# Starting the expert feed-forward steps one trip earlier inside the cross-attention loop

A Trainium2 kernel in raw Bass, reviewed for correctness before it was run.

## The reference

~~~python
import numpy as np
import jax
import jax.numpy as jnp
def _softmax(x, axis=-1):
    return jax.nn.softmax(x, axis=axis)
def _gelu(x):
    return jax.nn.gelu(x, approximate=True)
def _silu(x):
    return jax.nn.silu(x)
def _sigmoid(x):
    return jax.nn.sigmoid(x)
def _layernorm(x, axis=-1, eps=1e-05):
    m = jnp.mean(x, axis=axis, keepdims=True)
    v = jnp.var(x, axis=axis, keepdims=True)
    return (x - m) / jnp.sqrt(v + eps)
def _scatter_add(tgt, idx, src, axis=0):
    return tgt.at[idx].add(src)
def _segment_sum(src, seg, n):
    return jax.ops.segment_sum(src, seg, n)
kernel_name = 'mk_decoder_preln_d1_seqx_r8_230709'
def setup_inputs(seed: int=0):
    np.random.seed(seed)
    _w = jnp.asarray
    def _rec_inputs():
        import jax
        import jax.numpy as jnp
        _rk = jax.random.key(seed)
        x = -0.0002928 + 1 * jax.random.normal(jax.random.fold_in(_rk, 1), (2, 256, 128), jnp.float32)
        _lenS = 256 - jax.random.randint(jax.random.fold_in(_rk, 7), (2,), 0, max(1, 256 // 4) + 1, jnp.int32)
        _lenS2 = 512 - jax.random.randint(jax.random.fold_in(_rk, 8), (2,), 0, max(1, 512 // 4) + 1, jnp.int32)
        _ctx_1024P = jax.random.normal(jax.random.fold_in(_rk, 11), (2, 16, 128), jnp.float32)
        _ctx_1024c = jax.random.dirichlet(jax.random.fold_in(_rk, 511), 0.3 * jnp.ones((16,), jnp.float32), (2, 512))
        _ctx_1024t = jnp.einsum('bsk,bkd->bsd', _ctx_1024c, _ctx_1024P)
        _ctx_1024t = _ctx_1024t * jax.lax.rsqrt(jnp.mean(jnp.square(_ctx_1024t)) + 1e-12) * 0.953939
        ctx_1024 = -1.39393e-06 + 0.999914 * (_ctx_1024t + 0.3 * jax.random.normal(jax.random.fold_in(_rk, 611), (2, 512, 128), jnp.float32))
        _validS = jnp.arange(256)[None, :] < _lenS[:, None]
        _validS2 = jnp.arange(512)[None, :] < _lenS2[:, None]
        _causal = jnp.tril(jnp.ones((256, 256), dtype=bool))
        mask_1x1xSxS2_ik1 = jnp.where(jnp.broadcast_to(_validS2[0:1, None, None, :], (1, 1, 256, 512)), 1, 0).astype(jnp.int32)
        return (x, ctx_1024, mask_1x1xSxS2_ik1)
    x, ctx_1024, mask_1x1xSxS2_ik1 = _rec_inputs()
    def _L0_attn_setup():
        import jax, jax.numpy as jnp
        import numpy as np
        NUM_HEADS = 16
        HIDDEN = 128
        ATTN_DIM = 64
        HEAD_OUT = 64
        OUT_DIM = 128
        BATCH, SEQ = (2, 256)
        def _split_heads(y, h):
            b, s, _ = y.shape
            return y.reshape(b, s, h, -1).transpose(0, 2, 1, 3)
        key = jax.random.key(seed)
        ks = jax.random.split(key, 9)
        s_in = 1.0 / np.sqrt(HIDDEN)
        s_o = 1.0 / np.sqrt(NUM_HEADS * HEAD_OUT)
        return {'x': jax.random.normal(ks[0], (BATCH, SEQ, HIDDEN), dtype=jnp.float32), 'Wq': jax.random.uniform(ks[1], (HIDDEN, NUM_HEADS * ATTN_DIM), jnp.float32, -s_in, s_in), 'bq': jax.random.uniform(ks[2], (NUM_HEADS * ATTN_DIM,), jnp.float32, -s_in, s_in), 'Wk': jax.random.uniform(ks[3], (HIDDEN, NUM_HEADS * ATTN_DIM), jnp.float32, -s_in, s_in), 'bk': jax.random.uniform(ks[4], (NUM_HEADS * ATTN_DIM,), jnp.float32, -s_in, s_in), 'Wv': jax.random.uniform(ks[5], (HIDDEN, NUM_HEADS * HEAD_OUT), jnp.float32, -s_in, s_in), 'bv': jax.random.uniform(ks[6], (HIDDEN, NUM_HEADS * HEAD_OUT)[1:], jnp.float32, -s_in, s_in), 'Wo': jax.random.uniform(ks[7], (NUM_HEADS * HEAD_OUT, OUT_DIM), jnp.float32, -s_o, s_o), 'bo': jax.random.uniform(ks[8], (OUT_DIM,), jnp.float32, -s_o, s_o)}
    _L0_attn_all = _L0_attn_setup()
    _L0_attn_in = {k: v for k, v in _L0_attn_all.items() if k in ('Wq', 'bq', 'Wk', 'bk', 'Wv', 'bv', 'Wo', 'bo')}
    del _L0_attn_all
    def _L0_xattn_setup():
        import jax, jax.numpy as jnp
        import numpy as np
        B, S, D, H = (2, 256, 128, 16)
        HD = D // H
        key = jax.random.key(seed)
        ks = jax.random.split(key, 8)
        s = 0.02
        return {'Q': jax.random.normal(ks[0], (B, S, D), jnp.float32), 'K': jax.random.normal(ks[1], (B, S, D), jnp.float32), 'V': jax.random.normal(ks[2], (B, S, D), jnp.float32), 'mask': jax.random.randint(ks[3], (1, 1, S, S), 0, 2, jnp.int32), 'Wq': jax.random.normal(ks[4], (D, D), jnp.float32) * s, 'bq': jnp.zeros((D,), jnp.float32), 'Wk': jax.random.normal(ks[5], (D, D), jnp.float32) * s, 'bk': jnp.zeros((D,), jnp.float32), 'Wv': jax.random.normal(ks[6], (D, D), jnp.float32) * s, 'bv': jnp.zeros((D,), jnp.float32), 'Wo': jax.random.normal(ks[7], (D, D), jnp.float32) * s, 'bo': jnp.zeros((D,), jnp.float32)}
    _L0_xattn_all = _L0_xattn_setup()
    _L0_xattn_in = {k: v for k, v in _L0_xattn_all.items() if k in ('Wq', 'bq', 'Wk', 'bk', 'Wv', 'bv', 'Wo', 'bo')}
    del _L0_xattn_all
    def _L0_ffn_setup():
        import jax, jax.numpy as jnp
        import numpy as np
        B, S, H = (4, 256, 128)
        D = 256
        E = 8
        K = 2
        key = jax.random.key(seed)
        ks = jax.random.split(key, 8)
        w = lambda k, shape: jax.random.normal(k, shape, jnp.float32) * 0.02
        return {'hidden_states': jax.random.normal(ks[0], (B, S, H), jnp.float32), 'gate_w': w(ks[1], (H, E)), 'w_gate': w(ks[2], (E, H, D)), 'w_up': w(ks[3], (E, H, D)), 'w_down': w(ks[4], (E, D, H)), 'ws_gate': w(ks[5], (H, D)), 'ws_up': w(ks[6], (H, D)), 'ws_down': w(ks[7], (D, H))}
    _L0_ffn_all = _L0_ffn_setup()
    _L0_ffn_in = {k: v for k, v in _L0_ffn_all.items() if k in ('gate_w', 'w_gate', 'w_up', 'w_down', 'ws_gate', 'ws_up', 'ws_down')}
    del _L0_ffn_all
    return {'x': x, 'ctx_1024': ctx_1024, 'mask_1x1xSxS2_ik1': mask_1x1xSxS2_ik1, 'L0_attn_Wq': _L0_attn_in['Wq'], 'L0_attn_bq': _L0_attn_in['bq'], 'L0_attn_Wk': _L0_attn_in['Wk'], 'L0_attn_bk': _L0_attn_in['bk'], 'L0_attn_Wv': _L0_attn_in['Wv'], 'L0_attn_bv': _L0_attn_in['bv'], 'L0_attn_Wo': _L0_attn_in['Wo'], 'L0_attn_bo': _L0_attn_in['bo'], 'L0_xattn_Wq': _L0_xattn_in['Wq'], 'L0_xattn_bq': _L0_xattn_in['bq'], 'L0_xattn_Wk': _L0_xattn_in['Wk'], 'L0_xattn_bk': _L0_xattn_in['bk'], 'L0_xattn_Wv': _L0_xattn_in['Wv'], 'L0_xattn_bv': _L0_xattn_in['bv'], 'L0_xattn_Wo': _L0_xattn_in['Wo'], 'L0_xattn_bo': _L0_xattn_in['bo'], 'L0_ffn_gate_w': _L0_ffn_in['gate_w'], 'L0_ffn_w_gate': _L0_ffn_in['w_gate'], 'L0_ffn_w_up': _L0_ffn_in['w_up'], 'L0_ffn_w_down': _L0_ffn_in['w_down'], 'L0_ffn_ws_gate': _L0_ffn_in['ws_gate'], 'L0_ffn_ws_up': _L0_ffn_in['ws_up'], 'L0_ffn_ws_down': _L0_ffn_in['ws_down']}
def reference(x, ctx_1024, mask_1x1xSxS2_ik1, L0_attn_Wq, L0_attn_bq, L0_attn_Wk, L0_attn_bk, L0_attn_Wv, L0_attn_bv, L0_attn_Wo, L0_attn_bo, L0_xattn_Wq, L0_xattn_bq, L0_xattn_Wk, L0_xattn_bk, L0_xattn_Wv, L0_xattn_bv, L0_xattn_Wo, L0_xattn_bo, L0_ffn_gate_w, L0_ffn_w_gate, L0_ffn_w_up, L0_ffn_w_down, L0_ffn_ws_gate, L0_ffn_ws_up, L0_ffn_ws_down):
    import jax
    import jax.numpy as jnp
    def _L0_attn_ref(x, Wq, bq, Wk, bk, Wv, bv, Wo, bo):
        import jax, jax.numpy as jnp
        import numpy as np
        NUM_HEADS = 16
        HIDDEN = 128
        ATTN_DIM = 64
        HEAD_OUT = 64
        OUT_DIM = 128
        BATCH, SEQ = (2, 256)
        def _split_heads(y, h):
            b, s, _ = y.shape
            return y.reshape(b, s, h, -1).transpose(0, 2, 1, 3)
        h = NUM_HEADS
        q = _split_heads(x @ Wq + bq, h)
        k = _split_heads(x @ Wk + bk, h)
        v = _split_heads(x @ Wv + bv, h)
        scale = 1.0 / jnp.sqrt(jnp.float32(ATTN_DIM))
        pattern = jnp.einsum('bhid,bhjd->bhij', k, q) * scale
        prob = jax.nn.softmax(pattern, axis=-2)
        out = jnp.einsum('bhis,bhid->bhsd', prob, v)
        b, _, s, dv = out.shape
        concat = out.transpose(0, 2, 1, 3).reshape(b, s, h * dv)
        return concat @ Wo + bo
    def _L0_xattn_ref(Q, K, V, mask, Wq, bq, Wk, bk, Wv, bv, Wo, bo):
        import jax, jax.numpy as jnp
        import numpy as np
        B, S, D, H = (2, 256, 128, 16)
        HD = D // H
        b = Q.shape[0]
        q = (Q @ Wq + bq).reshape(b, -1, H, HD).transpose(0, 2, 1, 3)
        k = (K @ Wk + bk).reshape(b, -1, H, HD).transpose(0, 2, 1, 3)
        v = (V @ Wv + bv).reshape(b, -1, H, HD).transpose(0, 2, 1, 3)
        scale = jnp.sqrt(jnp.asarray(HD, q.dtype))
        scores = jnp.einsum('bhqd,bhkd->bhqk', q, k) / scale
        scores = jnp.where(mask == 0, -jnp.inf, scores)
        attn = jax.nn.softmax(scores, axis=-1)
        ctx = jnp.einsum('bhqk,bhkd->bhqd', attn, v)
        concat = ctx.transpose(0, 2, 1, 3).reshape(b, -1, H * HD)
        return concat @ Wo + bo
    def _L0_ffn_ref(hidden_states, gate_w, w_gate, w_up, w_down, ws_gate, ws_up, ws_down):
        import jax, jax.numpy as jnp
        import numpy as np
        B, S, H = (4, 256, 128)
        D = 256
        E = 8
        K = 2
        b, s, h = hidden_states.shape
        x = hidden_states.reshape(-1, h)
        scores = jax.nn.softmax(x @ gate_w, axis=-1)
        topk_w, topk_idx = jax.lax.top_k(scores, K)
        topk_w = topk_w / (jnp.sum(topk_w, axis=-1, keepdims=True) + 1e-20)
        onehot = jax.nn.one_hot(topk_idx, E, dtype=x.dtype)
        w_per_expert = jnp.einsum('nke,nk->ne', onehot, topk_w)
        y = jnp.zeros_like(x)
        for e in range(E):
            hid = jax.nn.silu(x @ w_gate[e]) * (x @ w_up[e])
            y = y + w_per_expert[:, e:e + 1] * (hid @ w_down[e])
        shared = jax.nn.silu(x @ ws_gate) * (x @ ws_up) @ ws_down
        return (y + shared).reshape(b, s, h)
    x = x + _L0_attn_ref(_layernorm(x, axis=-1), L0_attn_Wq, L0_attn_bq, L0_attn_Wk, L0_attn_bk, L0_attn_Wv, L0_attn_bv, L0_attn_Wo, L0_attn_bo)
    x = x + _L0_xattn_ref(_layernorm(x, axis=-1), ctx_1024, ctx_1024, mask_1x1xSxS2_ik1, L0_xattn_Wq, L0_xattn_bq, L0_xattn_Wk, L0_xattn_bk, L0_xattn_Wv, L0_xattn_bv, L0_xattn_Wo, L0_xattn_bo)
    x = x + _L0_ffn_ref(_layernorm(x, axis=-1), L0_ffn_gate_w, L0_ffn_w_gate, L0_ffn_w_up, L0_ffn_w_down, L0_ffn_ws_gate, L0_ffn_ws_up, L0_ffn_ws_down)
    return x
_drawn_inputs = setup_inputs
def setup_inputs(seed=0):
    import zlib
    import numpy as np
    out = dict(_drawn_inputs(seed))
    spreads = {'L0_xattn_bq': (0.0, 0.8),
     'L0_xattn_bk': (0.0, 0.8),
     'L0_xattn_bv': (0.0, 0.388),
     'L0_xattn_bo': (0.0, 0.1)}
    factors = {'L0_attn_Wq': 4.736,
     'L0_attn_bq': 8.0,
     'L0_attn_Wk': 4.729,
     'L0_attn_bk': 8.0,
     'L0_attn_bo': 3.016,
     'L0_xattn_Wq': 8.0,
     'L0_xattn_Wk': 8.0,
     'L0_ffn_gate_w': 8.0,
     'L0_ffn_w_gate': 8.0,
     'L0_ffn_w_up': 8.0,
     'L0_ffn_w_down': 8.0,
     'L0_ffn_ws_gate': 6.956,
     'L0_ffn_ws_up': 6.879,
     'L0_ffn_ws_down': 6.906}
    for name, (base, spread) in spreads.items():
        noise = np.random.default_rng([zlib.crc32(name.encode()), seed]).standard_normal(out[name].shape)
        drawn = base * np.exp(spread * noise) if base else spread * noise
        out[name] = jnp.asarray(drawn.astype(out[name].dtype))
    for name, factor in factors.items():
        out[name] = (out[name] * factor).astype(out[name].dtype)
    return out
~~~

## The kernel before

This version passed the check below.

Parts that the change does not touch are left out, as marked.

~~~python
from contextlib import ExitStack
import concourse.bass as bass
from concourse import mybir
F32 = mybir.dt.float32
BF16 = mybir.dt.bfloat16
F32R = mybir.dt.float32r
ALU = mybir.AluOpType
ACT = mybir.ActivationFunctionType
AX = mybir.AxisListType
P = 128
B, S, D = 2, 256, 128
C = S // P
NC_ = B * C
T = B * S
H1, HD1 = 16, 64
NP = H1 // 2
H2, HD2 = 16, 8
SK = 512
KC = SK // P
TK = B * SK
PARTS = 3
KSTACK = PARTS * PARTS * HD2
HG = 4
NG = H2 // HG
CW = P // HG
NE, FF = 8, 256
FC = FF // P
EPS = 1e-5
BIG_PARTS = ((0, 0), (0, 1), (1, 0))
MASKED = 1e30
BANK = 512
SCALE1 = 1.0 / 8.0
SCALE2 = float(HD2) ** -0.5
PT_SLOTS = 8
WARM_UP = 17
PT_BANK, O_BANK, MID_BANK = 4, 6, 7
N_SELF = B * NP
N_CROSS = B * H2
LAG_T, LAG_V = 2, 3
LAST_G = N_SELF + N_CROSS + LAG_T + 1
BETWEEN = {
    11: [("residual", 0, 0)],
    12: [("turn", 0, 0), ("turned", 0, 0), ("q", 0, 0), ("parts", 0, 0)],
    N_SELF + 3: [("residual", 1, 0)],
    N_SELF + 6: [("turn", 1, 0)],
    N_SELF + 7: [("turned", 1, 0)],
    N_SELF + 8: [("q", 1, 0)],
    N_SELF + 9: [("parts", 1, 0)],
    N_SELF + 23: [("turn_o2", 0, 0)],
    N_SELF + 24: [("turned_o2", 0, 0)],
    N_SELF + 25: [("wo2", 0, 0)],
    N_SELF + 26: [("residual2", 0, 0)],
    N_SELF + 28: [("turn2", 0, 0)],
    N_SELF + 29: [("turned2", 0, 0)],
    N_SELF + 30: [("gate", 0, 0)],
    N_SELF + 31: [("shift", 0, 0)],
    N_SELF + 32: [("gate_exp", 0, 0)],
}
VALUES2 = {}
for k in range(B * NG):
    later = {B * NG - 2: (1, 1, 2, 2), B * NG - 1: (0, 0, 0, 0)}.get(k, (1, 1, 3, 3))
    for kc in range(KC):
        VALUES2.setdefault(HG * (k + 1) + LAG_T + later[kc], []).append((k, kc))
O2_BANK = [O_BANK] * (B * NG - 1) + [MID_BANK]
O_READY = {max(n for n in VALUES2 if (k, KC - 1) in VALUES2[n]) + 1: k for k in range(B * NG)}
SPLIT_N = 5
FFN_G, FFN_EARLY = N_SELF + N_CROSS + 1, 3
LAG_D = 2
BY_POOL = 5
N_FFN = B * (NE + 1)
FFN_BETWEEN = {
    1: [("weights", 0, 0)],
    3: [("turn_o2", 1, 0), ("turned_o2", 1, 0)],
    4: [("wo2", 1, 0), ("residual2", 1, 0)],
    6: [("turn2", 1, 0), ("turned2", 1, 0)],
    7: [("gate", 1, 0)],
    8: [("shift", 1, 0), ("gate_exp", 1, 0)],
    11: [("weights", 1, 0)],
}
WO1 = {}
for p in range(NP):
    WO1.setdefault(p - p % 2 + 4, []).append((0, p))
for p in range(NP):
    WO1.setdefault(max(NP + p - p % 2 + 4, 14 + p // 2), []).append((1, p))
O1_BANK = (O_BANK, PT_BANK)
MASK_G = (4, 6)
QSETS = ((0, 4), (4, H2))
def y_bank(j, c):
    return O_BANK if j == N_FFN - 1 and c == C - 1 else 4 + j % 2
def cycle(g):
    return g % 2 == 0 and g <= N_SELF
def items():
    out = [("x_t", 0, "dve"), ("kx", 0, "act"), ("kx", 1, "act")]
    for p in range(NP):
        out += [("q", p, "dve"), ("k", p, "dve")]
        if p == 2:
            out += [("vx", 0, "act"), ("vx", 1, "act")]
    return out
ITEMS = items()
V_BANKS = ((5, 6, 7, 4), (5, 6, 7, 4))
V_ITEMS = {g: [(c, half) for c in (2 * g, 2 * g + 1) for half in (0, 1)] for g in range(NC_ // 2)}
def evacuated(j):
    engine = ITEMS[j][2]
    return engine, sum(1 for x in ITEMS[:j + 1] if x[2] == engine)
def index_of(kind, which):
    return [x[:2] for x in ITEMS].index((kind, which))
def build(nc, a, out):
    with ExitStack() as ctx:
        def sb(name, shape, dt=F32):
            return ctx.enter_context(nc.sbuf_tensor(name, shape, dt))
        def retired(name, shape, dt=F32):
            with nc.sbuf_tensor(name, shape, dt) as t:
                return t
        def part_tiles(name, count):
            return [sb(f"{name}_parts{i}", [P, FF], F32R) for i in range(count)]
        def sem(name):
            return ctx.enter_context(nc.semaphore(name))
        ps = ctx.enter_context(nc.psum_tensor("ps", [P, 8, BANK], F32))
        ident = sb("ident", [P, P])
        x_in = sb("x_in", [P, NC_, D])
        x_bo = sb("x_bo", [P, NC_, D])
        x1 = sb("x1", [P, NC_, D])
        x1_bo = x_bo
        x2 = x_in
        bo1 = sb("bo1", [P, D])
        bo2 = sb("bo2", [P, D])
        stats = sb("stats", [P, NC_, 6])
        mean_var = sb("mean_var", [P, NC_, 2])
        var_eps = sb("var_eps", [P, NC_])
        minus_half = sb("minus_half", [P, NC_])
        rstd = sb("rstd", [P, NC_])
        minus_mean = sb("minus_mean", [P, C])
        offset = sb("offset", [P, C])
        x_hat = sb("x_hat", [P, NC_, D])
        x_hat_t = sb("x_hat_t", [P, T])
        w_in1 = retired("w_in1", [P, 3, H1 * HD1])
        wg = retired("wg", [P, NE + 1, FF])
        tiles = part_tiles("w_in1", 12)
        late_tiles, tiles = tiles[:NE], tiles[NE + 1:]
        wq1, wk1, wv1 = (w_in1[:, i, :] for i in range(3))
        wo1 = sb("wo1", [P, NP, D])
        biases = sb("biases", [P, 3 * NP + 2])
        bias1 = biases[:, 0:3 * NP].rearrange("p (i n) -> p i n", i=3)
        bias2 = biases[:, 3 * NP:3 * NP + 2]
        bq1_s = sb("bq1_s", [P, NP])
        q1_high = retired("q1_high", [P, NP, T], F32R)
        q1_t = sb("q1_t", [P, NP, T])
        k1_high = retired("k1_high", [P, NP, T], F32R)
        place_k1 = sb("place_k1", [P, NP // 2, T])
        tiles += part_tiles("k1", 8)
        v1 = retired("v1", [P, NC_, H1 * HD1])
        wd = sb("wd", [P, NE + 1, FC, D])
        tiles += part_tiles("v1", 7)
        v_parts = retired("v_parts", [P, 2, H1 * HD1 + T], F32R)
        wv1_parts, xv_parts = v_parts[:, :, 0:H1 * HD1], v_parts[:, :, H1 * HD1:]
        o1_t = retired("o1_t", [P, B, NP, S])
        place_o1 = sb("place_o1", [P, NP, S])
        tiles += part_tiles("o1", 8)
        low1 = sb("low1", [P, 2, 2, C])
        sum1 = sb("sum1", [P, 2, 2, C])
        rec1 = sb("rec1", [P, 2, 2, C])
        prob1 = sb("prob1", [P, 3, 2, C * S])
        prob1_t = sb("prob1_t", [P, 2, 2, C * S])
        prob1_flat = prob1[:, :, :, :].rearrange("p a r n -> p (a r n)")
        prob1_t_flat = prob1_t[:, :, :, :].rearrange("p a r n -> p (a r n)")
        k2_parts = prob1_flat[:, PARTS * TK // 2:PARTS * TK].bitcast(BF16).rearrange("p (j t) -> p j t", j=PARTS)
        context = retired("context", [P, 3, TK])
        wu = sb("wu", [P, NE + 1, FF])
        tiles += part_tiles("context", 3)
        ctx_t, k2_t, k2_rest = (context[:, i, :] for i in range(3))
        wq2 = sb("wq2", [P, D])
        wk2 = sb("wk2", [P, D])
        wv2 = sb("wv2", [P, D])
        wo2 = sb("wo2", [P, D])
        bv2 = sb("bv2", [P, H2, HD2])
        mask_add = sb("mask_add", [P, C, SK])
        q2_t = sb("q2_t", [P, S])
        q2_rest = sb("q2_rest", [P, S])
        q2_parts = sb("q2_parts", [P, PARTS, S], BF16)
        qk1_low = retired("qk1_low", [P, B, 2, NP, S], F32R)
        k2_stack = sb("k2_stack", [KSTACK, B, H2, SK], BF16)
        qk_parts = retired("qk_parts", [P, 2, 2, H1 * HD1], F32R)
        q2_stack = sb("q2_stack", [KSTACK, H2, T], BF16)
        v2 = sb("v2", [P, B * KC, H2, CW])
        low2 = sb("low2", [P, 2, C])
        o_raw = sb("o_raw", [P, S])
        rec2 = sb("rec2", [P, C, HG])
        o2 = sb("o2", [P, NC_, D])
        o2_t = sb("o2_t", [P, S])
        mask_in = [t[:, :, :].rearrange("p c d -> p (c d)").bitcast(mybir.dt.int32) for t in (x1, o2)]
        def attn_tile(t, i):
            return t[:, 2 * i:2 * i + 2, :].rearrange("p a n -> p (a n)")
        score2 = [attn_tile(q1_t, i).rearrange("p (c k) -> p c k", c=C) for i in (0, 1)]
        prob2 = [attn_tile(*x).rearrange("p (c k) -> p c k", c=C) for x in ((q1_t, 2), (q1_t, 3), (place_k1, 0))]
        prob2_t = [attn_tile(place_k1, 1)]
        prob2_t += [prob1_flat[:, i * KC * S:(i + 1) * KC * S] for i in range(3)]
        prob2_t += [prob1_t_flat[:, i * KC * S:(i + 1) * KC * S] for i in range(2)]
        prob2_t = [x.rearrange("p (k t) -> p k t", t=S) for x in prob2_t]
        prob2_t += [place_o1[:, KC * i:KC * (i + 1), :] for i in range(2)]
        gate_w = sb("gate_w", [P, NE])
        silu = [q1_t[:, i, :] for i in (0, 1)]
        hid = [q1_t[:, i, :].rearrange("p (f t) -> p f t", f=FC) for i in (2, 3, 4)]
        y_part = [place_k1[:, 2 + i, 0:C * D].rearrange("p (c n) -> p c n", c=C) for i in (0, 1)]
        acc = place_k1[:, 0, :].rearrange("p (c n) -> p c n", c=NC_)
        y_out = place_k1[:, 1, :].rearrange("p (c n) -> p c n", c=NC_)
        tiles += part_tiles("own", 2 * (NE + 1) * 2 + 2 * B - len(tiles) - len(late_tiles))
        x_parts = [[tiles.pop() for _ in range(2)] for _ in range(B)]
        pair_of = iter([tuple(tiles[i:i + 2]) for i in range(0, len(tiles) - 1, 2)]
                       + [tuple(late_tiles[i:i + 2]) for i in range(0, len(late_tiles) - 1, 2)])
        w_parts = [[next(pair_of) for _ in range(NE + 1)] for _ in range(2)]
        rank = sb("rank", [P, NC_, NE])
        logit = sb("logit", [P, NC_, NE])
        gate_e = sb("gate_e", [P, NC_, NE])
        gate_s = sb("gate_s", [P, NC_, NE])
        pick = sb("pick", [P, NC_, NE])
        pick1 = sb("pick1", [P, NC_, NE])
        pick2 = sb("pick2", [P, NC_, NE])
        rest = sb("rest", [P, NC_, NE])
        w_e = sb("w_e", [P, NC_, NE])
        col = sb("col", [P, 6, NC_])
        k2_dram = nc.dram_tensor("k2_dram", [PARTS, D, TK], BF16, kind="Internal").ap()
        q2_dram = nc.dram_tensor("q2_dram", [B, PARTS, D, S], BF16, kind="Internal").ap()
        d_x, d_wk2, d_wv2, d_wq2 = map(sem, ("d_x", "d_wk2", "d_wv2", "d_wq2"))
        d_ctx, d_wv1, d_wo1 = map(sem, ("d_ctx", "d_wv1", "d_wo1"))
        d_qk = [[sem(f"d_w{n}1_{half}") for half in range(2)] for n in "qk"]
        d_bias, d_mask, d_bo, d_wo2, d_ffn, d_wd = map(sem, ("d_bias", "d_mask", "d_bo", "d_wo2", "d_ffn", "d_wd"))
        d_kdram, d_out = map(sem, ("d_kdram", "d_out"))
        d_kstack = [sem(f"d_kstack{b}") for b in range(B)]
        d_qdram = [sem(f"d_qdram{b}") for b in range(B)]
        d_qstack = [[sem(f"d_qstack{b}_{i}") for i in range(len(QSETS))] for b in range(B)]
        s_const, s_ident = map(sem, ("s_const", "s_ident"))
        s_dve, s_pool = map(sem, ("s_dve", "s_pool"))
        s_v = sem("s_v")
        s_vev = {0: sem("s_vev_act"), 1: sem("s_vev_dve")}
        s_item = sem("s_item")
        s_ev = {"act": sem("s_ev_act"), "dve": sem("s_ev_dve")}
        s_bq, s_whi, s_qkparts, s_xhi, s_hi1 = map(sem, ("s_bq", "s_whi", "s_qkparts", "s_xhi", "s_hi1"))
        s_var, s_rstd, s_xhat, s_xhat_ps, s_xhat_t = map(sem, ("s_var", "s_rstd", "s_xhat", "s_xhat_ps", "s_xhat_t"))
        s_kparts, s_qparts, s_maskadd = map(sem, ("s_kparts", "s_qparts", "s_maskadd"))
        s_offset = sem("s_offset")
        s_xbo, s_x1, s_x1bo, s_x2 = map(sem, ("s_xbo", "s_x1", "s_x1bo", "s_x2"))
        s_score1, s_low1, s_exp1, s_rec1, s_norm1 = map(sem, ("s_score1", "s_low1", "s_exp1", "s_rec1", "s_norm1"))
        s_turn1, s_pt1, s_pt1a, s_pv1, s_o1 = map(sem, ("s_turn1", "s_pt1", "s_pt1a", "s_pv1", "s_o1"))
        s_wo, s_q2ps, s_q2t = map(sem, ("s_wo", "s_q2ps", "s_q2t"))
        s_v2 = sem("s_v2")
        s_score2, s_low2, s_exp2 = map(sem, ("s_score2", "s_low2", "s_exp2"))
        s_turn2a, s_turn2b, s_pt2a, s_pt2b = map(sem, ("s_turn2a", "s_turn2b", "s_pt2a", "s_pt2b"))
        s_pv2, s_oraw, s_oturn, s_o2 = map(sem, ("s_pv2", "s_oraw", "s_oturn", "s_o2"))
        s_o2turn, s_o2t = map(sem, ("s_o2turn", "s_o2t"))
        s_vparts, s_wparts, s_xparts = map(sem, ("s_vparts", "s_wparts", "s_xparts"))
        s_logit, s_lshift, s_gexp, s_we = map(sem, ("s_logit", "s_lshift", "s_gexp", "s_we"))
        s_g, s_u, s_silu, s_hid, s_y, s_ypart, s_acc = map(sem, (
            "s_g", "s_u", "s_silu", "s_hid", "s_y", "s_ypart", "s_acc"))
        s_ysum = sem("s_ysum")
        def chunks(ap):
            return ap.rearrange("b (c p) d -> p (b c) d", p=P)
        block = ctx.enter_context(nc.Block())
        @block.sync
        def _(sp):
            def load(dst, src, s):
                sp.dma_start(dst, src).then_inc(s, 16)
            load(x_in[:, 0:C, :], a["x"][:, 0:C, :], d_x)
            load(wk1[:, 0:BANK], a["L0_attn_Wk"][:, 0:BANK], d_qk[1][0])
            load(ctx_t, a["ctx_1024"], d_ctx)
            load(wk2[:, :], a["L0_xattn_Wk"], d_wk2)
            load(wv2[:, :], a["L0_xattn_Wv"], d_wv2)
            load(wv1, a["L0_attn_Wv"], d_wv1)
# ... lines 268 to 438 left out
        def _(act):
# ... lines 440 to 542 left out
            for g in range(LAST_G + 2):
# ... lines 544 to 572 left out
                if n in O_READY:
# ... lines 574 to 577 left out
                    nc.scalar.copy(o_raw[:, :], ps[:, O2_BANK[k], 0:S]).then_inc(s_oraw, 1)
                if 0 <= n < N_CROSS:
                    exp2(n)
                if 0 <= n - LAG_T < N_CROSS:
                    act.wait_ge(s_turn2b, n - LAG_T + 1)
                    nc.scalar.copy(prob2_t[(n - LAG_T) % PT_SLOTS][:, 2:4, :],
                                   ps[:, PT_BANK + 1, :].rearrange("p (k t) -> p k t", k=2)).then_inc(s_pt2b, 1)
                if FFN_G <= g < FFN_G + FFN_EARLY:
                    silu_step(g - FFN_G)
            for i in range(FFN_EARLY, N_FFN):
                silu_step(i)
            out_c = chunks(out)
# ... lines 590 to 594 left out
        def _(pe):
# ... lines 596 to 815 left out
            def expert_step(i):
                if i == 0:
                    pe.wait_ge(s_low2, C * N_CROSS)
                if i < N_FFN:
                    b, k = divmod(i, NE + 1)
# ... lines 821 to 838 left out
                if i >= LAG_D:
                    j = i - LAG_D
                    e = (j % (NE + 1) - 1) % (NE + 1)
                    if j == 0:
                        pe.wait_ge(s_pt2a, N_CROSS)
                        pe.wait_ge(s_pt2b, N_CROSS)
                        pe.wait_ge(d_wd, 32)
                    pe.wait_ge(s_hid, j + 1)
# ... lines 847 to 859 left out
            for g in range(LAST_G + 1):
# ... lines 861 to 863 left out
                if cycle(g) and g < N_SELF:
                    scores1(g)
                    scores1(g + 1)
                if 1 <= n + 1 < N_CROSS:
                    scores2(n + 1)
                if g == 0:
# ... lines 870 to 878 left out
                if cycle(g) and g >= 2:
                    turn1(g - 1)
                    for what in BETWEEN.get(g, ()):
                        if what[0] == "q":
                            between(what)
                if 0 <= n - LAG_T < N_CROSS:
                    turn2(n - LAG_T)
                if cycle(g) and g >= 2:
                    values1(g - 2)
                    values1(g - 1)
                if n + 1 == 0:
                    scores2(0)
                if FFN_G <= g < FFN_G + FFN_EARLY:
                    expert_step(g - FFN_G)
                if n in O_READY:
                    turn_outputs2(O_READY[n])
                for k, kc in VALUES2.get(n, ()):
                    values2(k, kc)
            for i in range(FFN_EARLY, N_FFN + LAG_D):
                expert_step(i)
        @block.vector
        def _(dve):
# ... lines 901 to 1090 left out
            for g in range(LAST_G + 1):
# ... lines 1092 to 1121 left out
                if n == 0:
                    dve.wait_ge(s_maskadd, C)
                if 0 <= n < N_CROSS:
                    low_scores2(n)
                if g == N_SELF:
# ... lines 1127 to 1129 left out
                if not (cycle(g) and g < N_SELF):
                    for what in BETWEEN.get(g, ()):
                        between(what)
                if 0 <= n - LAG_T < N_CROSS:
                    dve.wait_ge(s_turn2a, n - LAG_T + 1)
                    nc.vector.tensor_copy(prob2_t[(n - LAG_T) % PT_SLOTS][:, 0:2, :],
                                          ps[:, PT_BANK, :].rearrange("p (k t) -> p k t", k=2)).then_inc(s_pt2a, 1)
                if n in O_READY:
# ... lines 1138 to 1142 left out
                    nc.vector.tensor_tensor(
                        o2[:, b * C:(b + 1) * C, hg * HG * HD2:(hg + 1) * HG * HD2].rearrange("p c (g d) -> p c g d", g=HG),
                        o[:, :, :, 0:HD2], rec2[:, :, :].unsqueeze(3).to_broadcast([P, C, HG, HD2]), ALU.mult
                        ).then_inc(s_o2, 1)
                if FFN_G <= g < FFN_G + FFN_EARLY:
                    hidden_step(g - FFN_G)
            for i in range(FFN_EARLY, N_FFN + LAG_D):
                hidden_step(i)
INPUTS = ["x", "ctx_1024", "mask_1x1xSxS2_ik1", "biases"]
# ... lines 1152 to 1154 left out
def kernel(**inputs):
# ... lines 1156 to 1168 left out
    for name in INPUTS:
        array = np.ascontiguousarray(laid[name])
        arrays[f"in_{name}"] = array
        aps[name] = nc.dram_tensor(f"in_{name}", array.shape, mybir.dt.from_np(array.dtype), kind="ExternalInput").ap()
    out = nc.dram_tensor("out", (B, S, D), F32, kind="ExternalOutput").ap()
# ... lines 1174 to 1176 left out
~~~

## The change

The tail of the cross-attention loop leaves TensorE with little to do, so the first feed-forward steps are interleaved there. The change moves the first step from trip 49 to trip 48 and interleaves four steps instead of three. The early steps still end on the last trip, and one fewer step is left for the loop that follows. The arithmetic is unchanged; only the issue order on TensorE, ScalarE and VectorE moves.

~~~diff
--- before.py
+++ after.py
@@ -63,9 +63,9 @@
         VALUES2.setdefault(HG * (k + 1) + LAG_T + later[kc], []).append((k, kc))
 O2_BANK = [O_BANK] * (B * NG - 1) + [MID_BANK]
 O_READY = {max(n for n in VALUES2 if (k, KC - 1) in VALUES2[n]) + 1: k for k in range(B * NG)}
 SPLIT_N = 5
-FFN_G, FFN_EARLY = N_SELF + N_CROSS + 1, 3
+FFN_G, FFN_EARLY = N_SELF + N_CROSS, 4
 LAG_D = 2
 BY_POOL = 5
 N_FFN = B * (NE + 1)
 FFN_BETWEEN = {
~~~

## The check

The check is the build for the chip, then a run in the instruction-level simulator with its race detector on. The run must end, and the outputs must be finite and agree with the reference within bounds. The ways it can end:

A. it passes
B. a data race: two accesses to the same memory (SBUF, PSUM or DRAM) that nothing orders, a PSUM bank conflict among them
C. a semaphore race: a wait that different increments can meet, or an increment or clear that is not ordered with a wait and can change what the wait sees
D. deadlock or hang: instructions wait on each other for ever, whether the build finds the cycle, the simulator stops, or the run times out
E. NaN or inf turns up in an output or on the way
F. wrong values: finite, but they differ from the reference by more than the check allows
G. a read of memory that was never written or still holds another tile's data, or an access out of bounds
H. the build refuses the kernel: no space, an operand or instruction that the hardware rules do not allow, or a check of the builder such as low-precision accumulation
I. the chip stops the program with an error

## The review, before the run

**Numbers.** `N_SELF` = 16, `N_CROSS` = 32 and `LAST_G` = 51. The largest `O_READY` key is 35 and must fall on trip 51, so n = g − 16. Before, steps 0, 1, 2 ran at g = 49, 50, 51 and step 3 was the first one after the loop. Now steps 0 to 3 run at g = 48, 49, 50, 51.

**Score banks.** `expert_step(0)` waits with `pe.wait_ge(s_low2, C * N_CROSS)`, which is 64. VectorE finishes `low_scores2(31)` at g = 47, so the wait is met and the score banks have been read.

**Transpose banks 4 and 5.** The first down projection (j = 0) moves to g = 50. It waits for `s_pt2a` and `s_pt2b` to reach 32. Both engines copy head 31 at n = 33, which is g = 49. Safe.

**`silu` over `score2[0]`.** Head 30 is its last user. `turn2(30)` comes before `expert_step(0)` on TensorE, so its wait on the exponentials should still cover the tile.

**`hid[0]` and `hid[1]` over `score2[1]`.** Head 31's exponential is the last reader. Before, `turn2(31)` preceded step 0 and ordered this directly. Now the order rests on `s_silu`, since ScalarE issues `silu_step(0)` after `exp2(31)`. ScalarE's queue is strict FIFO (the Trainium skill, "PSUM — Partial Sum Buffer"), so this is probably enough, but it is thinner than before.

**`hid[2]`, `acc`, `y_part`.** These overlay `prob2[0]`, `prob2[2]` and `prob2_t[0]`. Their last readers are `turn2(30)`, `turn2(29)` and `values2(6, …)`, all on TensorE by g = 48. The new writes come from g = 50 on. Safe.

**Gate weights.** `("weights", 0, 0)` at step 1 now runs at g = 49. `gate_exp` runs at g = 48. Safe.

**Output groups.** `VALUES2` puts group 6 at n = 31 and 32, and group 7 entirely at n = 34. `O_READY` is therefore {…, 33: 6, 35: 7}. At g = 49, `expert_step(1)` precedes `turn_outputs2(6)` on TensorE but needs nothing from group 6. Safe.

**Step 3 at g = 51, the place that deserves the least trust.** `FFN_BETWEEN[3]` is `[("turn_o2", 1, 0), ("turned_o2", 1, 0)]`, the transpose of batch 1's attention output. The TensorE tail loop calls only `expert_step(i)`, so this work must be inside that function. The keys read as step numbers: batch 1's `weights` at 11 must precede the use of j = 10 at step 12, which rules out keying by j.

`turn_o2` for batch 1 reads all four of its head groups, so it needs group 7's `s_o2` increment, the eighth. In TensorE's trip the order is:

- `if FFN_G <= g < FFN_G + FFN_EARLY: expert_step(g - FFN_G)`
- `if n in O_READY: turn_outputs2(O_READY[n])`

At g = 51 the first line is now `expert_step(3)` and the second is `turn_outputs2(7)`. TensorE thus waits for `s_o2` = 8 before issuing the transposes of group 7. VectorE produces that eighth increment in its own `O_READY` block at n = 35. That block reads the transposed group and so must wait for `turn_outputs2(7)`, which should signal `s_oturn`. Each engine waits on the other.

ScalarE can still copy group 7 into `o_raw`, but that does not release TensorE. This is the unsatisfiable set of waits that the Trainium skill describes in "Debugging Trainium Hangs".

Before the change step 3 ran after trip 51, so `turn_outputs2(7)` had already been issued. Key 3 was the earliest legal place with `FFN_EARLY` = 3. The table was not moved with the constant.

**Remaining doubt.** The body of `expert_step` and the wait in `turn_o2` are not shown. The wait must exist, because batch 0 uses the same helper at `N_SELF + 23` after group 3. Without it the result would be a race on `o2`. Operands, shapes and numerics do not change.

A 7%, B 9%, C 2%, D 78%, E 1%, F 1%, G 1%, H 1%, I 0%.

Forecast: D.

## The result

The version deadlocked.

~~~text
DeadlockException: Deadlock detected!
simulate(): machine quiescent with 41 timeline(s) still parked — deadlock:
  core 0 I-115: parked on SemWait { wait: SyncWait { sync_type: semaphore, id: 196, ant_name: Some("s_ysum"), wait_mode: sem_ge_imm, wait_value: Some(5), wait_reg: None }, receive_overhead_ns: 0 }
  core 0 I-2441: parked on DeviceAcquire { device: Engine { engine: PE, component: WAIT_STAGE }, role: OTHER, parts: DeviceParts { mask: 65535, mode: 0 } }
  core 0 I-2441: parked on SemWait { wait: SyncWait { sync_type: semaphore, id: 179, ant_name: Some("s_o2"), wait_mode: sem_ge_imm, wait_value: Some(8), wait_reg: None }, receive_overhead_ns: 29 }
  core 0 I-2442: parked on DeviceAcquire { device: Engine { engine: PE, component: WAIT_STAGE }, role: OTHER, parts: DeviceParts { mask: 65535, mode: 0 } }
  core 0 I-2444: parked on DeviceAcquire { device: Engine { engine: PE, component: WAIT_STAGE }, role: OTHER, parts: DeviceParts { mask: 65535, mode: 0 } }
  core 0 I-2445: parked on DeviceAcquire { device: Engine { engine: PE, component: WAIT_STAGE }, role: OTHER, parts: DeviceParts { mask: 65535, mode: 0 } }
  core 0 I-2447: parked on DeviceAcquire { device: Engine { engine: PE, component: WAIT_STAGE }, role: OTHER, parts: DeviceParts { mask: 65535, mode: 0 } }
  core 0 I-2448: parked on DeviceAcquire { device: Engine { engine: PE, component: WAIT_STAGE }, role: OTHER, parts: DeviceParts { mask: 65535, mode: 0 } }
  core 0 I-2449: parked on DeviceAcquire { device: Engine { engine: PE, component: WAIT_STAGE }, role: OTHER, parts: DeviceParts { mask: 65535, mode: 0 } }
  core 0 I-2450: parked on DeviceAcquire { device: Engine { engine: PE, component: WAIT_STAGE }, role: OTHER, parts: DeviceParts { mask: 65535, mode: 0 } }
  core 0 I-2459: parked on DeviceAcquire { device: Engine { engine: PE, component: WAIT_STAGE }, role: OTHER, parts: DeviceParts { mask: 65535, mode: 0 }
~~~

## The repair

A later version passed the same check. Against the failing version:

~~~diff
--- before.py
+++ after.py
@@ -64,23 +64,23 @@
 O2_BANK = [O_BANK] * (B * NG - 1) + [MID_BANK]
 O_READY = {max(n for n in VALUES2 if (k, KC - 1) in VALUES2[n]) + 1: k for k in range(B * NG)}
 SPLIT_N = 5
 FFN_G, FFN_EARLY = N_SELF + N_CROSS, 4
 LAG_D = 2
 BY_POOL = 5
 N_FFN = B * (NE + 1)
 FFN_BETWEEN = {
     1: [("weights", 0, 0)],
-    3: [("turn_o2", 1, 0), ("turned_o2", 1, 0)],
-    4: [("wo2", 1, 0), ("residual2", 1, 0)],
-    6: [("turn2", 1, 0), ("turned2", 1, 0)],
-    7: [("gate", 1, 0)],
-    8: [("shift", 1, 0), ("gate_exp", 1, 0)],
+    4: [("turn_o2", 1, 0), ("turned_o2", 1, 0)],
+    5: [("wo2", 1, 0), ("residual2", 1, 0)],
+    7: [("turn2", 1, 0), ("turned2", 1, 0)],
+    8: [("gate", 1, 0)],
+    9: [("shift", 1, 0), ("gate_exp", 1, 0)],
     11: [("weights", 1, 0)],
 }
 WO1 = {}
 for p in range(NP):
     WO1.setdefault(p - p % 2 + 4, []).append((0, p))
 for p in range(NP):
     WO1.setdefault(max(NP + p - p % 2 + 4, 14 + p // 2), []).append((1, p))
 O1_BANK = (O_BANK, PT_BANK)
 MASK_G = (4, 6)
~~~

## Why

**Where the trips fall.** `N_SELF` = 16 and `N_CROSS` = 32, so `LAST_G` = 51 and the loop's last trip is g = 51. For k = 7, `VALUES2` places all four chunks at n = 4·8 + 2 + 0 = 34, so `O_READY` maps 35 to group 7. With n = g − 16 that is trip 51, the only trip left for it.

**What the change moves.** Before, `FFN_G` = 49 and `FFN_EARLY` = 3 put steps 0 to 2 on trips 49 to 51. Step 3 ran in `for i in range(FFN_EARLY, N_FFN + LAG_D):`, after the loop. Now `FFN_G` = 48 and `FFN_EARLY` = 4 put step 3 on trip 51. `FFN_BETWEEN[3]` still holds `("turn_o2", 1, 0)`, which turns batch 1's attention output. That output is complete only when group 7 has been written.

**The cycle, in code order.** In TensorE's trip 51, `expert_step(g - FFN_G)` stands before `turn_outputs2(O_READY[n])`. The waiter is in step 3 and needs `s_o2` at 8. VectorE's `O_READY` block adds one to `s_o2` per group, so the eighth increment belongs to group 7, also on trip 51. That block consumes the output that `turn_outputs2(7)` turns, and `turn_outputs2(7)` stands behind the waiter on TensorE. TensorE therefore waits for VectorE, and VectorE needs a TensorE instruction that is not yet reached.

VectorE's own order is not at fault. Its `O_READY` block precedes `hidden_step(3)` in the trip.

**The tool's message.** I-2441 is printed twice: parked on PE's `WAIT_STAGE`, and parked on `s_o2` with `wait_value: Some(8)`. Every other PE line printed is parked on acquiring that `WAIT_STAGE`. The list prints 11 lines for 41 parked timelines, and none of them is shown to be VectorE's wait. Lines 1138 to 1142 are left out, so the semaphore VectorE waits on there is inferred from the data it reads.

The line for I-115, parked on `s_ysum` at 5, fits work that lies downstream of the stall. Its engine and code line are not shown.

**The repair.** Moving key 3 to key 4 removes the fault. Step 4 is the first step of the loop after trip 51, so `turn_outputs2(7)` has been issued before TensorE waits for `s_o2` = 8. This is a cure, because the wait stays and its producer is now reachable.

Moving `wo2` and `residual2` from 4 to 5 frees the dictionary key and keeps them one step behind the transpose. Leaving a second literal entry under key 4 would have overwritten the first.

The moves 6→7, 7→8 and 8→9 keep the old spacing and do not touch this cycle. Whether any of them is needed for correctness was not run. The later entries still meet their deadlines: batch 1's first expert step is step 9 and `turned2` now sits at 7, while `gate_exp` at 9 still precedes `weights` at 11.

`FFN_G, FFN_EARLY = N_SELF + N_CROSS, 4` is unchanged in the repair and passes. The earlier start is therefore sound in itself as far as the check goes, and the fault is the table left at its old keys. Issuing `turn_outputs2` before `expert_step` in TensorE's trip, or keeping `FFN_EARLY` at 3 with the new `FFN_G`, should also break the cycle; neither was run.

## On a chip

The same program would hang on a chip: the Trainium skill's page "Debugging Trainium Hangs" gives an unsatisfiable set of semaphore waits as a cause of kernel hangs, with a stalled execute ending in a timeout. The cycle lies in the kernel's own waits and program order, not in a rule of the checker; no chip run is shown.

## The review in hindsight

The review was right in letter and cause. The deciding step was to place step 3 on trip 51 and then compare two adjacent lines of TensorE's trip, finding that "the first line is now `expert_step(3)` and the second is `turn_outputs2(7)`". It also predicted the value 8 on `s_o2`, which is the wait the tool names on PE.

It settled that `FFN_BETWEEN` is keyed by the step number by working out the deadline of `weights` at 11, although the body of `expert_step` is left out. Keyed by the lagged j, entry 3 would have run at step 5 and not hung on this wait, so that step mattered.

Its doubt about the wait inside `turn_o2` is closed by the message. Its doubt about `hid` over `score2[1]` is answered as far as the check goes, because the repair keeps the earlier start and passes with the race detector on. No real flaw shows in the argument.

## What to carry to other kernels

When a constant moves software-pipelined steps to other trips, recompute the trip of every entry in tables keyed by step, not only the steps themselves. For each entry that waits, trace what its last increment depends on, across engines, and check that every instruction of the waiting engine in that chain stands earlier in that engine's order, including the order of statements within one trip. The last trip deserves this first, since work that used to run after the loop may now run ahead of that trip's own final producer.
